# A change to a kernel

A Trainium2 kernel in raw Bass. Each change is traced through the code before it is run; then its result is given, and at the end why.

## The kernel

This version passes the check below. Parts that the changes do not touch are left out, as marked.

~~~python
import concourse.bass as bass
import concourse.mybir as mybir
import numpy as np
from contextlib import ExitStack
B, F, D, DENSE = 2048, 40, 64, 16
N1, N2 = 512, 256
P128 = 128
SIZES = (512, 512, 512, 512)
GROUPS = len(SIZES)
GB = max(SIZES)
FIRST_ROW = [sum(SIZES[:_g]) for _g in range(GROUPS)]
TILES = [_s // P128 for _s in SIZES]
PAIRS = F // 2
JP = 4
J0 = PAIRS - JP
B_ROWS = 16
B_PAIRS = 2 * B_ROWS * 2 * JP
# ... lines 18 to 40 stand in the diff
            out.append((a_items[a], False))
            a, now = a + 1, now + A_US
        elif b_here <= now:
            out.append((b_items[i], False))
# ... lines 45 to 50 stand in the diff
        if i < len(b_items) and a >= a0 + apart * (i - i0) and b_items[i][1] >= a_items[a][1]:
            out.append((b_items[i], i % 6 != 5))
            i += 1
        else:
            out.append((a_items[a], False))
# ... lines 56 to 69 stand in the diff
GROUP_UNITS = [group_units(_g) for _g in range(GROUPS)]
# ... lines 71 to 81 stand in the diff
PART = 32
PART_ENDS = (QUADS - PART, QUADS)
# ... lines 84 to 90 stand in the diff
    return part, q - (PART_ENDS[part - 1] if part else 0)
def z_place(block, half):
    part, at = z_part(block // 4)
    return 32 * (block % 4) + at, 2 * part + half
# ... lines 95 to 116 left out
def on_act(i):
    if i < len(RAMP_SUMS):
        return RAMP_SUMS[i]
    return UNITS[B_AT[i]][1][1] == B_ROWS or i % 6 != 5
def on_pool(i):
    return i >= len(RAMP_SUMS) and not on_act(i)
def act_sums(i):
    return sum(on_act(x) for x in range(i))
def pool_sums(i):
    return sum(on_pool(x) for x in range(i))
# ... lines 127 to 133 stand in the diff
HALF = GB // 2
MLP_STEPS = N1 // P128 + N2 // P128 + 1
W_COLS, WB_COLS = 2 * D, 2 * JP * D
CHUNK, W_SLOTS = 10 * W_COLS, 3
def w_layout(g):
# ... lines 139 to 145 stand in the diff
            at += CHUNK - at % CHUNK
        place[item] = at
        at += cols
    return place, -(-at // CHUNK)
# ... lines 150 to 152 left out
W_SETS = [0, W_LOADS[0], W_LOADS[0] + W_LOADS[1]]
def w_of(n):
    g, unit = UNITS[n]
    at = W_PLACES[min(g, 1)][0][unit[:2] if unit[0] == "b" else unit]
# ... lines 157 to 162 stand in the diff
def cut_at(c, cut):
    if c < W_SLOTS:
        return 0
    first = W_LAST[c - W_SLOTS] + 1
    return min(first + W_APART * cut, W_FIRST[c] - 8) if cut else first
# ... lines 168 to 188 stand in the diff
    at = red_at((g + 1) * QUADS - 1)
    return at + 0.01 * (m + 1) if g == GROUPS - 1 else int(at) + 8.6 + MLP_APART * m
def pair_needed(step):
    return step[1] * PAIRS + PAIRS - 1 - UNITS[step[2]][1][1]
def mix_at(n):
    g, (_, k) = UNITS[n]
# ... lines 195 to 226 stand in the diff
            need = pair_needed(step)
            while pair <= need:
                while pair not in landed:
                    marks.append(None)
                    due = max(due, now) + GATHER_US + REST_US
                    pool = max(pool + GATHER_US, due)
                    if len(marks) == sum(gathers(m) for m in range(RUN_END, issued + 1)):
                        landed[issued] = pool + LAND_US
                        issued += 1
# ... lines 236 to 249 stand in the diff
            pool = max(pool, now) + SUM_US
        room = int(step_us(steps[at + 1]) / 1.9) if at + 1 < len(steps) else 0
        room = max(room, 1 + int((now - due) / SPACE_US[0]) if count["main"] < RAMP_UNITS else 0)
# ... lines 253 to 259 stand in the diff
                pool, due = max(pool + GATHER_US + PAUSE_US, now), due + SPACE_US[0]
            else:
                pool = max(pool + GATHER_US, now + 1.9 * extra)
                if extra + 1 >= room:
                    due = max(now + 1.9 * extra - 1.0, due) + SPACE_US[issued // PAIRS]
# ... lines 265 to 269 left out
PE_STEPS, GATHER_MARKS, POOL_SUMS = schedule()
TR_UNIT, _units = [], 0
for _s in PE_STEPS:
    if _s[0] == "main":
# ... lines 274 to 280 stand in the diff
    steps += [(TR_UNIT[min(r + 1, JP - 1)] + 0.30005 + 0.00001 * r, ("vn", 0, r)) for r in range(JP)]
    steps += [(red_at(g * QUADS + end - 1) + 0.00001, ("z", g, p)) for g in range(GROUPS)
# ... lines 283 to 288 stand in the diff
ACT_STEPS = act_order()
Z_STEPS = [s for s in ACT_STEPS if s[0] in ("z", "zb")]
Z_COUNT = {s: n + 1 for n, s in enumerate(Z_STEPS)}
def z_tiles(step):
# ... lines 293 to 299 stand in the diff
    AX = mybir.AxisListType
    ctx = ExitStack()
    with ctx:
        def sb(name, shape, dt=fp32):
# ... lines 304 to 310 stand in the diff
        PB = sb("PB", [P128, PB_SLOTS, 2, WB_COLS])
        zB = sb("zB", [P128, GB // P128, B_PAIRS + REST_COLS])
        z = sb("z", [P128, ZT, GB])
        w1s = sb("w1s", [P128, ZT, N1])
        w2s = sb("w2s", [P128, N1 // P128, N2])
        w3s = sb("w3s", [P128, N2 // P128])
        b1s = sb("b1s", [P128, N1 // P128])
# ... lines 318 to 323 stand in the diff
        ranks = sb("ranks", [P128, HOT_TILES])
        rest = sb("rest", [P128, 512])
        Ups = ctx.enter_context(nc.psum_tensor("Ups", [P128, U_SLOTS, 2, 512], fp32))
        Zps = ctx.enter_context(nc.psum_tensor("Zps", [P128, 2, 512], fp32))
        idx_loaded = sem("idx_loaded")
        idx_rest = sem("idx_rest")
        rested = sem("rested")
        consts_loaded = sem("consts_loaded")
        ranks_made = sem("ranks_made")
        ids_loaded = [sem(f"ids_loaded{n}") for n in range(2)]
        ids_zeroed = sem("ids_zeroed")
        ids_spread = sem("ids_spread")
        hot_loaded = [sem(f"hot_loaded{n}") for n in range(JP)]
        hot_made = sem("hot_made")
        hot_read = sem("hot_read")
        back_done = sem("back_done")
        vn_done = sem("vn_done")
        ident_zeroed = sem("ident_zeroed")
        ident_ready = sem("ident_ready")
        sel_zeroed = sem("sel_zeroed")
        sel_ready = sem("sel_ready")
        gathered = [sem(f"gathered{n}") for n in range(STAGE_SLOTS)]
        natural = [sem(f"natural{n}") for n in range(JP)]
        wf_loaded = [sem(f"wf_loaded{n}") for n in range(W_SLOTS)]
        dense_loaded = sem("dense_loaded")
        tr_done = sem("tr_done")
        main_done = sem("main_done")
        red_done = sem("red_done")
        ztr_done = sem("ztr_done")
        mlp_done = sem("mlp_done")
        mul_done = sem("mul_done")
        sums_act = sem("sums_act")
        sums_dve = sem("sums_dve")
# ... lines 357 to 362 stand in the diff
        z_done = sem("z_done")
        mlp_out = sem("mlp_out")
        y_written = sem("y_written")
        block = ctx.enter_context(nc.Block())
        def wait(eng, s, value):
            if value > 0:
                eng.wait_ge(s, value)
        def natural_rows(m, t):
            g, r = divmod(m, PAIRS)
# ... lines 372 to 386 stand in the diff
            j = 2 * (JP - 1 - r) + f
            table = tables[ORDER[2 * J0 + j]].rearrange("(p k) e -> p (k e)", k=HOT_TILES)
            for rows in (slice(0, HOT_CUT), slice(HOT_CUT, HOT_ROWS)):
                eng.dma_start(V[rows, HOT_TABLES + j, :], table[rows, :]).then_inc(hot_loaded[r], 16)
        @block.sync
        def _(sp):
            sp.dma_start(idx[:, :TILES[0], :], ids[:, :TILES[0], :]).then_inc(idx_loaded, 16)
            for r in range(JP):
                j = 2 * (JP - 1 - r)
                if r < 2:
                    ends = (j, j + 2) if r == 0 else (0, j + 2)
                    sp.wait_ge(ids_zeroed, r + 1)
# ... lines 399 to 404 stand in the diff
                g, (_, k) = UNITS[n]
                a, rows = A_INDEX[n], SIZES[g]
                wait_v(sp, g * PAIRS + PAIRS - 1 - k)
                wait(sp, red_done, quads_before(a))
                lo, hi = slice(0, D), slice(D, 2 * D)
                for to, b, source, at in ((hi, 0, hi, k), (lo, 0, lo, k + 1), (lo, 1, hi, k + 2), (hi, 1, lo, k + 3)):
                    sp.dma_start(P[to, a % P_SLOTS, b, :rows], V[source, v_slot(g, at), :rows]
                                 ).then_inc(mixed[D_AT.index(n) % 2], 16)
            for c, (group, load) in enumerate(CHUNKS):
                while mixes < len(D_AT) and mix_at(D_AT[mixes]) < cut_at(c, 0):
# ... lines 415 to 422 stand in the diff
                        (w3s[:, :], w3),
                        (b1s[:, :], b1),
                        (b2s[:, :], b2),
                    ):
                        sp.dma_start(dst, src).then_inc(consts_loaded, 16)
                for g in range(GROUPS):
                    if c == w_of(J_LAST[g])[0] + 4:
                        t0, at = FIRST_ROW[g] // P128, B_PAIRS + REST_PAIRS
                        wait(sp, ztr_done, 2 * g)
                        sp.wait_ge(rest_zeroed, 1)
                        sp.dma_start(zB[:, :TILES[g], at:at + DENSE], dense[:, t0:t0 + TILES[g], :]
                                     ).then_inc(dense_loaded, 16)
                x = W_SETS[min(group, 1)] + load
                for cut in range(W_CUTS):
                    at = cut * CHUNK // W_CUTS
                    while mixes < len(D_AT) and mix_at(D_AT[mixes]) < cut_at(c, cut):
# ... lines 439 to 445 stand in the diff
            for n in D_AT[mixes:]:
                mix(n)
            sp.wait_ge(y_written, 16 * GROUPS)
        @block.gpsimd
        def _(pool):
# ... lines 451 to 458 left out
            marks, rests, issued, summed = iter(GATHER_MARKS), 0, 0, 0
            def row_sums(i):
# ... lines 461 to 463 left out
                pool.wait_ge(mul_done, n + 1)
                wait(pool, ztr_done, 2 * g)
# ... lines 466 to 473 left out
                pool.tensor_tensor(zB[:, t, at:at + 4 * JP], p[:, :, 0], p[:, :, 1], ALU.add).then_inc(sums_pool, 1)
            for m in range(JP, GROUPS * PAIRS):
                g, r = divmod(m, PAIRS)
                if m == PAIRS:
# ... lines 478 to 485 stand in the diff
                            summed += 1
                        issued += m >= RUN_END
# ... lines 488 to 504 stand in the diff
        def _(act):
            for r in range(JP):
                hot_table(act, r, 0)
            for step in ACT_STEPS:
                kind, g, x = step
                if kind == "sum":
# ... lines 511 to 514 left out
                    if x == 0:
                        act.wait_ge(mul_done, n + 1)
                        wait(act, ztr_done, 2 * group)
                    p = PB[:, g % PB_SLOTS, b, D * j:D * j + D]
                    last = act.activation(p, p, ACT.Copy, accum_out=zB[:, t, at:at + 1])
                    if x == 2 * j_fields(k) - 1:
                        last.then_inc(sums_act, 1)
                    continue
                rows = SIZES[g]
                if kind == "v":
                    slot = U_AT[("tr", g, x)] % U_SLOTS
                    act.wait_ge(tr_done, x + 1)
                    act.copy(V[:, v_slot(g, PAIRS - 1 - x), :rows], Ups[:, slot, 0, :rows]).then_inc(v_done, 1)
                elif kind == "vn":
                    slot = U_AT[("back", 0, x)] % U_SLOTS
                    at = P128 * (JP - 1 - x)
# ... lines 531 to 537 stand in the diff
                    if g and 2 * x == H2:
                        act.wait_ge(y_written, 16 * g)
                    act.copy(z[:, 2 * x:2 * x + 2, :rows], Zps[:, :, :rows]).then_inc(z_done, 1)
                elif kind == "zb":
                    slot = U_AT[("ztr", g, x)] % U_SLOTS
# ... lines 543 to 545 left out
                    if x:
                        act.copy(z[:, ZT - 1, :HALF], Ups[:, slot, 0, :HALF]).then_inc(z_done, 1)
                    else:
                        act.copy(z[:, ZB_TILE:ZB_TILE + 2, :rows], Ups[:, slot, :, :rows]).then_inc(z_done, 1)
                else:
                    slot = U_AT[("mlp", g, x)] % U_SLOTS
# ... lines 552 to 561 left out
                    else:
                        act.copy(z[:, H2, :P128], out[:, :P128]).then_inc(mlp_out, 1)
                        act.wait_ge(mlp_out, (g + 1) * MLP_STEPS)
                        act.dma_start(y[FIRST_ROW[g]:FIRST_ROW[g] + rows, :].rearrange("(t n) o -> t (n o)", n=P128),
# ... lines 566 to 573 stand in the diff
            dve.wait_ge(sel_zeroed, 1)
            dve.memset(sel[:, 31:32], 1.0).then_inc(sel_ready, 1)
            dve.wait_ge(ranks_made, 1)
            for r in range(JP):
# ... lines 578 to 584 left out
                for x in range(HOT_TILES):
                    n = HOT_TILES * r + x
                    before, last = divmod(n - HOT_SLOTS, HOT_TILES)
                    if n >= HOT_SLOTS and last == HOT_TILES - 1:
                        dve.wait_ge(tr_done, before + 1)
                    elif n >= HOT_SLOTS:
                        dve.wait_ge(hot_read, (HOT_TILES - 1) * before + last + 1)
                    dve.tensor_scalar(hot(n), V[:HOT_ROWS, j:j + 2, :].bitcast(i32), ranks[:HOT_ROWS, x:x + 1], None,
                                      ALU.is_equal).then_inc(hot_made, 1)
            def row_sums(n):
# ... lines 595 to 597 left out
                dve.wait_ge(mul_done, n + 1)
                wait(dve, ztr_done, 2 * g)
# ... lines 600 to 602 left out
                                  ).then_inc(sums_dve, 1)
            owed, copied = None, PAIRS
            for n in range(TOTAL):
                while copied < GROUPS * PAIRS and TR_UNIT[copied] < n:
# ... lines 607 to 623 stand in the diff
                    elif i >= 0 and on_pool(i):
                        dve.wait_ge(sums_pool, pool_sums(i + 1))
                    elif i >= 0:
                        dve.wait_ge(sums_dve, dve_sums(i + 1))
                    if B_INDEX[n] == 0:
# ... lines 629 to 635 stand in the diff
                    if unit[0] == "d":
                        v = p
                        mix, turn = D_AT.index(n) % 2, D_AT.index(n) // 2
                        dve.wait_ge(mixed[mix], 16 * 4 * (turn + 1))
                    else:
                        jp = v_slot(g, unit[2])
                        v = V[:, jp:jp + 1, :rows].to_broadcast([P128, 2, rows])
                        wait(dve, red_done, quads_before(A_INDEX[n]))
                    dve.tensor_tensor(p, Ups[:, slot, :, :rows], v, ALU.mult).then_inc(mul_done, 1)
# ... lines 645 to 651 stand in the diff
            pe.wait_ge(ident_ready, 1)
            pe.wait_ge(sel_ready, 1)
            def wait_slot(step):
                at = U_AT[step] - U_SLOTS
                if at < 0:
                    return
                kind, g, x = U_USES[at]
                if kind == "main":
                    pe.wait_ge(mul_done, x + 1)
                elif kind == "tr":
# ... lines 662 to 667 stand in the diff
                    pe.wait_ge(mlp_out, g * MLP_STEPS + x + 1)
# ... lines 669 to 674 stand in the diff
                if kind == "tr" and (g, x) < (0, JP):
                    j = HOT_TABLES + 2 * (JP - 1 - x)
                    pe.wait_ge(hot_loaded[x], 16 * 4)
                    for c in range(HOT_TILES):
                        n = HOT_TILES * x + c
                        pe.wait_ge(hot_made, n + 1)
                        for f in range(2):
                            last = pe.matmul(Ups[D * f:D * f + D, slot, 0, :], V[:HOT_ROWS, j + f, D * c:D * c + D],
                                             hot(n)[:, f, :], start=c == 0, stop=c == HOT_TILES - 1)
# ... lines 684 to 689 stand in the diff
                        last = pe.transpose(Ups[:, slot, 0, P128 * t:P128 * (t + 1)],
                                            V[:, v_slot(0, PAIRS - 1 - x), P128 * t:P128 * (t + 1)], ident[:, :])
# ... lines 692 to 698 stand in the diff
                elif kind == "main":
                    unit = UNITS[x][1]
                    k = unit[1]
                    c, at = w_of(x)
                    pe.wait_ge(wf_loaded[c % W_SLOTS], 16 * W_CUTS * (c // W_SLOTS + 1))
                    wait_v(pe, g * PAIRS + PAIRS - 1 - k)
                    for strip in range(4):
                        out = slice(32 * strip, 32 * strip + 32)
                        for b in range(2):
                            rows = slice(D * b, D * b + D)
                            if unit[0] == "b":
                                r0 = P128 * unit[2] + 32 * strip
                                cols = D * j_fields(k)
                                last = pe.matmul(Ups[out, slot, b, :cols], V[rows, v_slot(g, k), r0:r0 + 32],
                                                 wf[rows, c % W_SLOTS, at:at + cols], start=True, stop=True)
                            else:
                                bank, pair = b, k
                                if unit[0] == "d":
                                    bank = int(b == strip // 2)
                                    pair = k + 2 * bank + b
                                last = pe.matmul(Ups[out, slot, bank, :size],
                                                 wf[rows, c % W_SLOTS, at + 32 * strip:at + 32 * strip + 32],
                                                 V[rows, v_slot(g, pair), :size], start=True, stop=True)
                    last.then_inc(main_done, 1)
                elif kind == "red":
                    part, at = z_part(x)
                    units = quad_units(g * QUADS + x)
                    pe.wait_ge(mul_done, units[-1] + 1)
                    if at == 0:
                        copied = ("z", g, part - 1) if part else ("z", g - 1, len(PART_ENDS) - 1)
                        wait(pe, z_done, Z_COUNT.get(copied, 0))
# ... lines 730 to 737 left out
                    last.then_inc(red_done, 1)
                elif kind == "ztr":
                    end = B0[g] + TILES[g] if x else B0[g + 1]
                    pe.wait_ge(sums_act, act_sums(end))
                    wait(pe, sums_dve, dve_sums(end))
                    wait(pe, sums_pool, pool_sums(end))
# ... lines 744 to 753 left out
                    last.then_inc(ztr_done, 1)
                elif x < 4:
# ... lines 756 to 767 left out
                    for b in range(2):
                        rows = slice(D * b, D * b + D)
                        last = pe.matmul(Ups[:, slot, b, :HALF], w1s[rows, ZT - 1, cols], z[rows, ZT - 1, :HALF],
                                         start=False, stop=True)
                    last.then_inc(mlp_done, 1)
                elif x < 6:
                    for k in range(4):
                        if x == 4:
                            pe.wait_ge(mlp_out, g * MLP_STEPS + k + 1)
                        last = pe.matmul(Ups[:, slot, 0, :size], w2s[:, k, P128 * (x - 4):P128 * (x - 3)],
                                         h1[:, k, :size], start=k == 0, stop=k == 3)
                    last.then_inc(mlp_done, 1)
                else:
                    for k in range(2):
                        pe.wait_ge(mlp_out, g * MLP_STEPS + 5 + k)
                        for t in range(TILES[g]):
                            last = pe.matmul(Ups[32 * t:32 * t + 1, slot, 0, :P128], w3s[:, k:k + 1],
                                             z[:, H2 + k, P128 * t:P128 * (t + 1)], start=k == 0, stop=k == 1)
                    last.then_inc(mlp_done, 1)
def kernel(**inputs):
    import concourse.bacc as bacc
    from concourse.bass_utils import run_bass_kernel_spmd
    W = np.asarray(inputs["L0_rec_W"])
    W1 = np.asarray(inputs["W_top1"])
    first = {}
    for i in range(F):
        first[i] = sum(F - 1 - a for a in range(i)) - i - 1
# ... lines 795 to 800 stand in the diff
        for item, at in places.items():
            at += W_SETS[g] * CHUNK
            if item[0] == "b":
                for b in range(2):
                    for j in range(j_fields(item[1])):
                        n, swapped = pair(2 * item[1] + b, F - j_fields(item[1]) + j)
                        wu[b, :, at + D * j:at + D * j + D] = W[n].T if swapped else W[n]
            else:
                for _, half, i, j, turned, rows in unit_pairs(item):
                    n, swapped = pair(i, j)
                    wu[rows, :, at + D * half:at + D * half + D] = W[n].T if turned != swapped else W[n]
    for n, item in enumerate(A_ITEMS):
        for block, half, i, j, _, _ in unit_pairs(item):
# ... lines 814 to 823 left out
    arrays = {
# ... lines 825 to 829 left out
        "w1": w1,
        "b1": np.ascontiguousarray(np.asarray(inputs["b_top1"]).reshape(-1, P128).T),
        "w2": np.ascontiguousarray(inputs["W_top2"]),
# ... lines 833 to 845 stand in the diff
~~~

## The check

Each version is built for the chip and then run in the instruction-level simulator with its race detector on. The run must end, and the outputs must be finite and agree with the reference within bounds. A version can fail by a data race, a semaphore race, a deadlock, NaN or inf, wrong values, a read of memory that it has not written, or a refusal by the build. The simulator fills memory that was never written with NaN and refuses most reads of bytes that still belong to an earlier tile. The race detector takes semaphore waits and drains, with what follows from them, as order. Queue order serves between TensorE's matmuls and transposes, except in the row-tile case below; on another engine it does not order a compute instruction's write after an earlier compute instruction's read, whatever the distance. It also counts as data races, when nothing orders them, two engines on one PSUM bank and 32-partition quadrant, reads included; two matmuls from different row tiles of one tiling mode into one bank and quadrant; and two Pool instructions in which different Q7 cores both read or both write the same 16 partitions, the cores being counted from each operand's start partition. A wait on an engine's compute instruction covers its earlier compute instructions. Most reads of SBUF or PSUM bytes last written under another tensor's name are refused, padding included.

## Change 1, to the kernel above

~~~diff
--- before.py
+++ after.py
@@ -18,23 +18,33 @@
 B_KEYS = B_ROWS + 1
 REST_PAIRS, REST_COLS = 4 * (JP - 1), D
 ORDER = list(range(F))
-for _a, _b in ((31, 35), (23, 36), (21, 39)):
-    ORDER[_a], ORDER[_b] = _b, _a
+T_KEYS, T_VOCAB = (11, 7), (1000, 1000)
+T_COLS, V_COLS = 2 * JP * D, 2 * JP * D + D
+T_TILES = [-(-_v // P128) for _v in T_VOCAB]
+TABS = [(_i, _x) for _i, _n in enumerate(T_TILES) for _x in range(_n)]
+ROWS = ("b", "t")
+for _a, _b in ((31, 35), (23, 36), (21, 39), (22, 7), (23, 8), (15, 20)):
+    ORDER[_a], ORDER[_b] = ORDER[_b], ORDER[_a]
 HOT_ROWS, HOT_TILES, HOT_CUT = 125, 8, 112
-HOT_IDS, HOT_TABLES = J0, J0 + 2 * JP
+V_RING = 20
+HOT_IDS, HOT_TABLES = V_RING - 2 * JP, V_RING - 4 * JP
 def row_items(k):
     last = J0 if k < B_KEYS else PAIRS
-    out = [("b", k)] if k < B_KEYS else []
+    out = [("t" if k in T_KEYS else "b", k)] if k < B_KEYS else []
     out += [("a", k, jp) for jp in range(last - 1, k, -1)]
     return out + ([("d", k)] if k % 4 == 0 else [])
 A_US, DVE_US, ACT_US, HOT_US = 1.33, 1.15, 3.83, 42.0
-RAMP_TO, A_LAST = 10, 8
-def ramp_units(a_items, b_items):
+RAMP_TO, A_LAST, T_LATER, T_APART, B_APART = 8, 8, 2.0, 2, 1.95
+def ramp_units(a_items, row_units):
     here = {k: max(HOT_US, 14.0 + 10.4 * (J0 - k)) for k in range(PAIRS)}
+    b_items, t_items = [u for u in row_units if u[0] == "b"], [u for u in row_units if u[0] == "t"]
     out, a, i, now, act = [], 0, 0, HOT_US, HOT_US
     while a_items[a][1] >= RAMP_TO:
         a_here, b_here = here[a_items[a][1]], here[b_items[i][1]]
-        if b_here <= now and act <= now + DVE_US:
+        if t_items and here[t_items[0][1]] + T_LATER <= now and act <= now + DVE_US:
+            out.append((t_items.pop(0), True))
+            act, now = max(act, now + DVE_US) + ACT_US, now + DVE_US
+        elif b_here <= now and act <= now + DVE_US:
             out.append((b_items[i], True))
             i, act, now = i + 1, max(act, now + DVE_US) + ACT_US, now + DVE_US
         elif a_here <= now:
@@ -45,6 +55,7 @@
             i, now = i + 1, now + 2 * DVE_US
         else:
             now = min(a_here, b_here)
+    out += [(u, True) for u in t_items]
     a0, i0 = a, i
     apart = (len(a_items) - A_LAST - a0) / (len(b_items) - i0)
     while a < len(a_items) or i < len(b_items):
@@ -56,14 +67,18 @@
             a += 1
     return out
 def group_units(g):
-    a_items = [item for k in reversed(range(PAIRS)) for item in row_items(k) if item[0] != "b"]
-    b_items = [("b", k, t) for k in reversed(range(B_KEYS)) for t in range(TILES[g])]
+    a_items = [item for k in reversed(range(PAIRS)) for item in row_items(k) if item[0] not in ROWS]
+    b_items = [("t" if k in T_KEYS else "b", k, t) for k in reversed(range(B_KEYS)) for t in range(TILES[g])]
     if g == 0:
         return [item for item, _ in ramp_units(a_items, b_items)]
-    out, i = [], 0
+    t_items, b_items = [u for u in b_items if u[0] == "t"], [u for u in b_items if u[0] == "b"]
+    out, i, due = [], 0, 0.0
     for a, item in enumerate(a_items):
         out.append(item)
-        while i < len(b_items) and a >= 2 + 1.74 * i:
+        if t_items and item[1] <= t_items[0][1] and a >= due:
+            out.append(t_items.pop(0))
+            due = a + T_APART
+        while i < len(b_items) and a >= 2 + B_APART * i:
             out.append(b_items[i])
             i += 1
     return out
@@ -71,11 +86,12 @@
 U0 = [sum(len(_u) for _u in GROUP_UNITS[:_g]) for _g in range(GROUPS + 1)]
 UNITS = [(_g, _u) for _g in range(GROUPS) for _u in GROUP_UNITS[_g]]
 TOTAL = len(UNITS)
-A_AT = [_n for _n in range(TOTAL) if UNITS[_n][1][0] != "b"]
-B_AT = [_n for _n in range(TOTAL) if UNITS[_n][1][0] == "b"]
+A_AT = [_n for _n in range(TOTAL) if UNITS[_n][1][0] not in ROWS]
+B_AT = [_n for _n in range(TOTAL) if UNITS[_n][1][0] in ROWS]
+MAINS = [sum(UNITS[_x][1][0] != "t" for _x in range(_n)) for _n in range(TOTAL + 1)]
 A_INDEX = {_n: _a for _a, _n in enumerate(A_AT)}
 B_INDEX = {_n: _b for _b, _n in enumerate(B_AT)}
-A_ITEMS = [_u for _u in GROUP_UNITS[0] if _u[0] != "b"]
+A_ITEMS = [_u for _u in GROUP_UNITS[0] if _u[0] not in ROWS]
 A_COUNT = len(A_ITEMS)
 QUADS = (A_COUNT + 1) // 2
 D_AT = [_n for _n in range(TOTAL) if UNITS[_n][1][0] == "d"]
@@ -84,7 +100,7 @@
 ZB_TILE = 2 * len(PART_ENDS)
 ZT = ZB_TILE + 3
 H2 = ZB_TILE - 2
-RAMP_SUMS = [_act for _u, _act in ramp_units(A_ITEMS, [_u for _u in GROUP_UNITS[0] if _u[0] == "b"]) if _u[0] == "b"]
+RAMP_SUMS = [_act for _u, _act in ramp_units(A_ITEMS, [_u for _u in GROUP_UNITS[0] if _u[0] in ROWS]) if _u[0] in ROWS]
 B0 = [sum(B_KEYS * _t for _t in TILES[:_g]) for _g in range(GROUPS + 1)]
 def z_part(q):
     part = sum(q >= end for end in PART_ENDS)
@@ -127,7 +143,7 @@
 def dve_sums(i):
     return i - act_sums(i) - pool_sums(i)
 def v_slot(g, k):
-    return 2 * J0 + k - J0 if k >= J0 else g % 2 * J0 + k
+    return V_RING + k - J0 if k >= J0 else (J0 * g + J0 - 1 - k) % V_RING
 U_SLOTS, P_SLOTS, PB_SLOTS, STAGE_SLOTS = 3, 8, 3, 4
 HOT_SLOTS = P_SLOTS
 LAG = 3
@@ -139,7 +155,7 @@
     at, place = 0, {}
     for unit in GROUP_UNITS[g]:
         item = unit[:2] if unit[0] == "b" else unit
-        if item in place:
+        if unit[0] == "t" or item in place:
             continue
         cols = D * j_fields(item[1]) if item[0] == "b" else W_COLS
         if at % CHUNK + cols > CHUNK:
@@ -157,6 +173,8 @@
     return sum(W_LOADS[:g]) + at // CHUNK, at % CHUNK
 W_LAST, W_FIRST = {}, {}
 for _n in range(TOTAL):
+    if UNITS[_n][1][0] == "t":
+        continue
     W_LAST[w_of(_n)[0]] = _n
     W_FIRST.setdefault(w_of(_n)[0], _n)
 W_CUTS, W_APART, CONSTS_AT = 4, 2, W_SLOTS + 6
@@ -168,21 +186,41 @@
 J_LAST = [max(_n for _n in range(TOTAL) if UNITS[_n][0] == _g and UNITS[_n][1][1] >= J0) for _g in range(GROUPS)]
 def gathers(m):
     return 0 if m < JP else 2 * TILES[m // PAIRS]
-def stage_index(m):
-    g, r = divmod(m, PAIRS)
-    return g * (PAIRS - JP) + r - JP
+def from_table(m):
+    return PAIRS - 1 - m % PAIRS in T_KEYS
+STAGED = [_m for _m in range(GROUPS * PAIRS) if _m % PAIRS >= JP and not from_table(_m)]
+STAGE_INDEX = {_m: _x for _x, _m in enumerate(STAGED)}
+TABLED = [_m for _m in range(GROUPS * PAIRS) if from_table(_m)]
 def ring_count(m):
     g, r = divmod(m, PAIRS)
     if r < JP:
         return sum(gathers(x * PAIRS + r) for x in range(g + 1))
-    return sum(gathers(x) for x in range(m + 1)
-               if x % PAIRS >= JP and (stage_index(m) - stage_index(x)) % STAGE_SLOTS == 0)
+    return sum(gathers(x) for x in STAGED[STAGE_INDEX[m] % STAGE_SLOTS:STAGE_INDEX[m] + 1:STAGE_SLOTS])
+def pair_units(m):
+    g, r = divmod(m, PAIRS)
+    return [n for n in B_AT if UNITS[n][0] == g and UNITS[n][1][1] == PAIRS - 1 - r]
+def table_before(m):
+    x = TABLED.index(m)
+    return TABLED[x - 1] if x else None
 RUN_END, TIES_US, RAMP_UNITS = JP + 4, 40.0, 60
-HOT_STEPS = [("tr", 0, 0)] + [s for _r in range(1, JP) for s in (("tr", 0, _r), ("back", 0, _r - 1))] + [("back", 0, JP - 1)]
+HOT_TABS, TAB_FROM, TAB_APART = 8, 2.2, 3.0
+def hot_steps():
+    out, done = [], 0
+    for r in range(JP):
+        out.append(("tr", 0, r))
+        if r:
+            out.append(("back", 0, r - 1))
+        while done * JP < HOT_TABS * (r + 1):
+            out.append(("tab", 0, done))
+            done += 1
+    return out + [("back", 0, JP - 1)]
+HOT_STEPS = hot_steps()
 MLP_APART = 10
 def red_at(q):
     late = 1 if q % QUADS == PART_ENDS[0] else 0
     return min(quad_units(q)[-1] + LAG + 0.1 + late, TOTAL - 0.4 + 0.0001 * q)
+def tab_at(n):
+    return TAB_FROM + TAB_APART * (n - HOT_TABS)
 def ztr_at(g, x):
     return B_AT[B0[g + 1] - 1] + 7.2 - 8 * x
 def mlp_at(g, m):
@@ -195,32 +233,44 @@
     free = quads_before(A_INDEX[n])
     return max(n - 4, TR_UNIT[g * PAIRS + PAIRS - 1 - k] + 0.31, red_at(free - 1) + 0.01 if free else 0)
 def tr_before(m):
-    before = stage_index(m) - STAGE_SLOTS
-    if m % PAIRS < JP or before < 0:
+    if m % PAIRS < JP:
         return 0
-    return before // (PAIRS - JP) * PAIRS + before % (PAIRS - JP) + JP + 1
-def stage_free(m, transposed):
-    return transposed >= tr_before(m) and (m % PAIRS or m < 2 * PAIRS or transposed >= 0)
+    if from_table(m):
+        return 0 if table_before(m) is None else table_before(m) + 1
+    before = STAGE_INDEX[m] - STAGE_SLOTS
+    return 0 if before < 0 else STAGED[before] + 1
+def stage_free(m, transposed, units):
+    last = pair_units(table_before(m))[-1] + 4 if from_table(m) and table_before(m) is not None else 0
+    return transposed >= tr_before(m) and units >= last
+def v_before(m):
+    g, r = divmod(m, PAIRS)
+    if r < JP:
+        return J_LAST[g - 1] + 1 if g else 0
+    back = r - JP - V_RING + J0 * g
+    return U0[back // J0 + 1] if back >= 0 else 0
 SUM_US = 3.0
-STEP_US = {"main": 0.885, "red": 0.885, "tr": 0.65, "ztr": 1.0}
+STEP_US = {"main": 0.885, "red": 0.885, "tr": 0.65, "ztr": 1.0, "tab": 0.885}
 GATHER_US, PAUSE_US, REST_US, LAND_US = 1.25, 0.2, 0.6, 6.0
 SPACE_US = (1.5, 1.6, 1.7, 1.8)
 def step_us(step):
     if step[0] == "mlp":
         return 6.15 if step[2] < 4 else 3.6 if step[2] < 6 else 0.7
+    if step[0] == "main" and UNITS[step[2]][1][0] == "t":
+        return 0.0
     return STEP_US[step[0]]
 def schedule():
     steps = [(n, ("main", UNITS[n][0], n)) for n in range(TOTAL)]
     steps += [(red_at(q), ("red", *divmod(q, QUADS))) for q in range(GROUPS * QUADS)]
     steps += [(ztr_at(g, x), ("ztr", g, x)) for g in range(GROUPS) for x in range(2)]
     steps += [(mlp_at(g, m), ("mlp", g, m)) for g in range(GROUPS) for m in range(MLP_STEPS)]
+    steps += [(tab_at(n), ("tab", 0, n)) for n in range(HOT_TABS, len(TABS))]
     steps = [s for _, s in sorted(steps, key=lambda x: x[0])]
     landed, end = {}, 5.0
     for m in range(RUN_END):
         end += gathers(m) * GATHER_US
         landed[m] = end + 2.2
     owed, sums = [], []
-    out, marks, count, now, due, pair = list(HOT_STEPS), [], {"main": 0, "red": 0, "mlp": 0, "ztr": 0}, HOT_US, TIES_US, JP
+    out, marks, count, now, due, pair = list(HOT_STEPS), [], {"main": 0, "red": 0, "mlp": 0, "ztr": 0, "tab": 0}, HOT_US, TIES_US, JP
     issued, pool = RUN_END, end
     for at, step in enumerate(steps):
         if step[0] == "main":
@@ -236,14 +286,14 @@
                 now = max(now, landed[pair]) + STEP_US["tr"] + (1.3 if pair == need else 0)
                 out.append(("tr", *divmod(pair, PAIRS)))
                 pair += 1
-        if pair < issued and landed[pair] <= now and (pair < 2 * PAIRS or count["main"] >= U0[pair // PAIRS - 1] + 4):
+        if pair < issued and landed[pair] <= now and count["main"] >= v_before(pair) + (4 if pair >= PAIRS else 0):
             out.append(("tr", *divmod(pair, PAIRS)))
             now += STEP_US["tr"]
             pair += 1
         out.append(step)
         now += step_us(step)
         count[step[0]] += 1
-        if step[0] == "main" and UNITS[step[2]][1][0] == "b" and on_pool(B_INDEX[step[2]]):
+        if step[0] == "main" and UNITS[step[2]][1][0] in ROWS and on_pool(B_INDEX[step[2]]):
             owed.append((now + 2.0, B_INDEX[step[2]]))
         while owed and owed[0][0] <= now:
             sums.append((owed.pop(0)[1], len(marks)))
@@ -253,7 +303,7 @@
         if due > now + (0.9 if room > 1 else 0):
             continue
         for extra in range(max(room, 1)):
-            if issued == GROUPS * PAIRS or step[0] == "ztr" or not stage_free(issued, pair):
+            if issued == GROUPS * PAIRS or step[0] in ("ztr", "tab") or not stage_free(issued, pair, count["main"]):
                 break
             marks.append(None if extra else (step[0], count[step[0]]))
             if count["main"] < RAMP_UNITS:
@@ -274,7 +324,7 @@
         _units += 1
     elif _s[0] == "tr":
         TR_UNIT.append(_units - 0.5 + 0.0001 * len(TR_UNIT))
-U_USES = [s for s in PE_STEPS if s[0] != "red"]
+U_USES = [s for s in PE_STEPS if s[0] != "red" and not (s[0] == "main" and UNITS[s[2]][1][0] == "t")]
 U_AT = {s: k for k, s in enumerate(U_USES)}
 def act_order():
     steps = [(TR_UNIT[m] + 0.3, ("v", 0, m)) for m in range(PAIRS)]
@@ -283,6 +333,8 @@
               for p, end in enumerate(PART_ENDS)]
     steps += [(B_AT[i] + 1.5 + 0.2 * j, ("sum", i, j)) for i in range(len(B_AT)) if on_act(i)
               for j in range(2 * j_fields(UNITS[B_AT[i]][1][1]))]
+    steps += [(TR_UNIT[n * JP // HOT_TABS] + 0.30004 if n < HOT_TABS else tab_at(n) + 0.00001, ("tab", 0, n))
+              for n in range(len(TABS))]
     steps += [(ztr_at(g, x) + 0.00001, ("zb", g, x)) for g in range(GROUPS) for x in range(2)]
     steps += [(mlp_at(g, m) + 0.00001, ("mlp", g, m)) for g in range(GROUPS) for m in range(MLP_STEPS)]
     return [s for _, s in sorted(steps, key=lambda x: x[0])]
@@ -293,7 +345,7 @@
     if step[0] == "z":
         return (2 * step[2], 2 * step[2] + 1)
     return () if step[2] else (ZB_TILE, ZB_TILE + 1)
-def build(nc, ids, ids_hot, tables, dense, w_units, w1, b1, w2, b2, w3, y):
+def build(nc, ids, ids_hot, tables, dense, w_units, w1, b1, w2, b2, w3, y, t_in, t_rows):
     fp32, i32 = mybir.dt.float32, mybir.dt.int32
     ALU = mybir.AluOpType
     ACT = mybir.ActivationFunctionType
@@ -304,7 +356,7 @@
             return ctx.enter_context(nc.sbuf_tensor(name, shape, dt))
         def sem(name):
             return ctx.enter_context(nc.semaphore(name))
-        V = sb("V", [P128, 2 * J0 + JP, GB])
+        V = sb("V", [P128, V_RING + JP, GB])
         VN = sb("VN", [P128, 2, GB // P128, WB_COLS])
         wf = sb("wf", [P128, W_SLOTS, CHUNK])
         P = sb("P", [P128, P_SLOTS, 2, GB])
@@ -318,6 +370,7 @@
         b2s = sb("b2s", [P128, N2 // P128])
         h1 = sb("h1", [P128, N1 // P128, GB])
         stage = sb("stage", [P128, STAGE_SLOTS, GB // P128, P128])
+        UT = sb("UT", [P128, GB // P128 * 2 * V_COLS + P128])
         idx = sb("idx", [P128, B // P128, F], i32)
         ident = sb("ident", [P128, P128])
         sel = sb("sel", [P128, 63])
@@ -357,6 +410,12 @@
         sums_pool = sem("sums_pool")
         halved = sem("halved")
         rest_zeroed = sem("rest_zeroed")
+        tab_loaded = [sem(f"tab_loaded{n}") for n in range(len(T_KEYS))]
+        tab_done = sem("tab_done")
+        tab_copied = sem("tab_copied")
+        tab_stored = [sem(f"tab_stored{n}") for n in range(4)]
+        rows_stored = sem("rows_stored")
+        tabled = [sem(f"tabled{n}") for n in range(GB // P128)]
         v_done = sem("v_done")
         v_copied = sem("v_copied")
         mixed = [sem(f"mixed{n}") for n in range(2)]
@@ -372,15 +431,32 @@
             if r < JP:
                 at = P128 * (JP - 1 - r)
                 return VN[:, g % 2, t, at:at + P128]
-            return stage[:, stage_index(m) % STAGE_SLOTS, t, :]
+            if from_table(m):
+                at = 2 * V_COLS * t + T_COLS
+                return UT[:, at:at + P128]
+            return stage[:, STAGE_INDEX[m] % STAGE_SLOTS, t, :]
         def wait_v(eng, m):
             if m < PAIRS:
                 eng.wait_ge(v_done, m + 1)
             else:
                 eng.wait_ge(v_copied, m - PAIRS + 1)
-        def landed(m):
+        def landed(m, t):
             r = m % PAIRS
-            return natural[r] if r < JP else gathered[stage_index(m) % STAGE_SLOTS]
+            return natural[r] if r < JP else tabled[t] if from_table(m) else gathered[STAGE_INDEX[m] % STAGE_SLOTS]
+        def wait_landed(eng, m):
+            if from_table(m):
+                for t in range(TILES[m // PAIRS]):
+                    eng.wait_ge(tabled[t], 16 * 2 * (TABLED.index(m) + 1))
+            else:
+                eng.wait_ge(landed(m, 0), 16 * ring_count(m))
+        def table_in(i):
+            return w1s[:, :, :].rearrange("p k n -> p (k n)")[:, 1792 * (i % 2):1792 * (i % 2) + 1792]
+        def table_out(n):
+            at = 2 * (n % 2)
+            return h1[:, at:at + 2, :] if n % 4 < 2 else z[:, 2 + at:4 + at, :]
+        def wait_stored(eng, tiles):
+            for x in range(4):
+                wait(eng, tab_stored[x], 16 * 2 * len(range(x, tiles, 4)))
         def hot(n):
             return P[:HOT_ROWS, n % HOT_SLOTS, :, :]
         def hot_table(eng, r, f):
@@ -399,6 +475,14 @@
                     sp.dma_start(V[0:P128:32, HOT_IDS + ends[0]:HOT_IDS + ends[1], :].bitcast(i32),
                                  ids_hot[ends[0]:ends[1], :].partition_broadcast(4)).then_inc(ids_loaded[r], 16)
                 hot_table(sp, r, 1)
+                if r == 0:
+                    for i in range(min(2, len(T_KEYS))):
+                        cols = T_COLS + P128 * T_TILES[i]
+                        sp.dma_start(table_in(i)[:, :cols], t_in[i]).then_inc(tab_loaded[i], 16)
+            for i, k in enumerate(T_KEYS):
+                for f in range(2):
+                    sp.dma_start(t_rows[i][f][:, T_COLS * (1 - f):T_COLS * (1 - f) + D],
+                                 tables[ORDER[2 * k + f]][:, :]).then_inc(rows_stored, 16)
             sp.dma_start(idx[:, TILES[0]:, :], ids[:, TILES[0]:, :]).then_inc(idx_rest, 16)
             mixes = 0
             def mix(n):
@@ -415,8 +499,9 @@
                     mix(D_AT[mixes])
                     mixes += 1
                 if c >= W_SLOTS:
-                    sp.wait_ge(main_done, cut_at(c, 0))
+                    sp.wait_ge(main_done, MAINS[cut_at(c, 0)])
                 if c == CONSTS_AT:
+                    sp.wait_ge(tab_done, len(TABS))
                     for dst, src in (
                         (w1s[:, :, :], w1),
                         (w2s[:, :, :], w2.rearrange("(k p) n -> p k n", p=P128)),
@@ -439,7 +524,7 @@
                         mix(D_AT[mixes])
                         mixes += 1
                     if c >= W_SLOTS and cut:
-                        sp.wait_ge(main_done, cut_at(c, cut))
+                        sp.wait_ge(main_done, MAINS[cut_at(c, cut)])
                     sp.dma_start(wf[:, c % W_SLOTS, at:at + CHUNK // W_CUTS],
                                  w_units[:, x * CHUNK + at:x * CHUNK + at + CHUNK // W_CUTS]
                                  ).then_inc(wf_loaded[c % W_SLOTS], 16)
@@ -478,8 +563,14 @@
                     pool.wait_ge(idx_rest, 16)
                 if r == 0 and g > 1:
                     pool.wait_ge(mul_done, U0[g - 1])
+                if m == TABLED[0]:
+                    pool.wait_ge(rows_stored, 16 * 2 * len(T_KEYS))
+                if g == 0 and from_table(m):
+                    wait_stored(pool, sum(T_TILES[:T_KEYS.index(PAIRS - 1 - r) + 1]))
                 wait(pool, tr_done, tr_before(m))
                 for t in range(TILES[g]):
+                    if from_table(m) and table_before(m) is not None:
+                        pool.wait_ge(mul_done, pair_units(table_before(m))[t] + 1)
                     for f in range(2):
                         while m >= RUN_END and summed < len(POOL_SUMS) and POOL_SUMS[summed][1] <= issued:
                             row_sums(POOL_SUMS[summed][0])
@@ -488,17 +579,23 @@
                         mark = next(marks) if m >= RUN_END else None
                         if mark:
                             kind, count = mark
+                            count = MAINS[count] if kind == "main" else count
                             pool.wait_ge({"main": main_done, "red": red_done, "mlp": mlp_done}[kind], count)
                         elif m >= RUN_END:
                             rests += 1
                             pool.memset(rest[:, :] if m >= PAIRS else rest[:, :P128], 0.0).then_inc(rested, 1)
                             pool.wait_ge(rested, rests)
                         field = ORDER[2 * (PAIRS - 1 - r) + f]
+                        if from_table(m):
+                            at = V_COLS * (2 * t + f)
+                            to, rows = UT[:, at:at + V_COLS], t_rows[T_KEYS.index(PAIRS - 1 - r)][f]
+                        else:
+                            to, rows = natural_rows(m, t)[:, D * f:D * f + D], tables[field]
                         pool.indirect_dma_start(
-                            out=natural_rows(m, t)[:, D * f:D * f + D], out_offset=None, in_=tables[field][:, :],
+                            out=to, out_offset=None, in_=rows[:, :],
                             in_offset=bass.IndirectOffsetOnAxis(
                                 ap=idx[:, FIRST_ROW[g] // P128 + t, field:field + 1], axis=0),
-                        ).then_inc(landed(m), 16)
+                        ).then_inc(landed(m, t), 16)
             for i, _ in POOL_SUMS[summed:]:
                 row_sums(i)
         @block.scalar
@@ -531,7 +628,23 @@
                     act.wait_ge(back_done, x + 1)
                     act.copy(VN[:, 0, :, at:at + P128],
                              Ups[:, slot, 0, :].rearrange("p (t e) -> p t e", e=P128)).then_inc(vn_done, 1)
+                elif kind == "tab":
+                    i, tile = TABS[x]
+                    slot = U_AT[step] % U_SLOTS
+                    act.wait_ge(tab_done, x + 1)
+                    wait(act, tab_stored[x % 4], 16 * 2 * (x // 4))
+                    act.copy(table_out(x), Ups[:, slot, :, :]).then_inc(tab_copied, 1)
+                    act.wait_ge(tab_copied, x + 1)
+                    ids_here = min(P128, T_VOCAB[i] - P128 * tile)
+                    for f in range(2):
+                        act.dma_start(t_rows[i][f][P128 * tile:P128 * tile + ids_here, D * f:D * f + T_COLS],
+                                      table_out(x)[:ids_here, f, :]).then_inc(tab_stored[x % 4], 16)
+                    if i + 2 < len(T_KEYS) and tile == T_TILES[i] - 1:
+                        cols = T_COLS + P128 * T_TILES[i + 2]
+                        act.dma_start(table_in(i + 2)[:, :cols], t_in[i + 2]).then_inc(tab_loaded[i + 2], 16)
                 elif kind == "z":
+                    if g == 0 and x == 0:
+                        wait_stored(act, len(TABS))
                     act.wait_ge(red_done, g * QUADS + PART_ENDS[x])
                     if g:
                         act.wait_ge(mlp_done, (g - 1) * MLP_STEPS + 4)
@@ -566,8 +679,8 @@
                                       z[0:P128:32, H2, :P128]).then_inc(y_written, 16)
         @block.vector
         def _(dve):
-            first = HOT_TABLES - 2
-            dve.memset(V[:, first:HOT_TABLES, :], 0.0).then_inc(ids_zeroed, 1)
+            first = HOT_IDS + 2 * JP - 2
+            dve.memset(V[:, first:first + 2, :], 0.0).then_inc(ids_zeroed, 1)
             dve.memset(V[:, HOT_IDS:first, :], 0.0).then_inc(ids_zeroed, 1)
             dve.memset(zB[:, :, B_PAIRS:], 0.0).then_inc(rest_zeroed, 1)
             dve.memset(sel[:, :], 0.0).then_inc(sel_zeroed, 1)
@@ -607,17 +720,18 @@
                     g, r = divmod(copied, PAIRS)
                     slot = U_AT[("tr", g, r)] % U_SLOTS
                     dve.wait_ge(tr_done, copied + 1)
-                    if r < JP:
-                        dve.wait_ge(mul_done, J_LAST[g - 1] + 1)
-                    elif g > 1:
-                        dve.wait_ge(mul_done, U0[g - 1])
+                    wait(dve, mul_done, v_before(copied))
                     dve.tensor_copy(V[:, v_slot(g, PAIRS - 1 - r), :SIZES[g]], Ups[:, slot, 0, :SIZES[g]]
                                     ).then_inc(v_copied, 1)
                     copied += 1
                 g, unit = UNITS[n]
-                rows, slot, k = SIZES[g], U_AT[("main", g, n)] % U_SLOTS, unit[1]
-                dve.wait_ge(main_done, n + 1)
-                if unit[0] == "b":
+                rows, k = SIZES[g], unit[1]
+                if unit[0] == "t":
+                    dve.wait_ge(tabled[unit[2]], 16 * 2 * (TABLED.index(g * PAIRS + PAIRS - 1 - k) + 1))
+                else:
+                    slot = U_AT[("main", g, n)] % U_SLOTS
+                    dve.wait_ge(main_done, MAINS[n + 1])
+                if unit[0] in ROWS:
                     i = B_INDEX[n] - PB_SLOTS
                     if i >= 0 and on_act(i):
                         dve.wait_ge(sums_act, act_sums(i + 1))
@@ -629,7 +743,10 @@
                         dve.wait_ge(vn_done, JP)
                     cols = D * j_fields(k)
                     v = VN[:, g % 2, unit[2]:unit[2] + 1, WB_COLS - cols:].to_broadcast([P128, 2, cols])
-                    dve.tensor_tensor(PB[:, B_INDEX[n] % PB_SLOTS, :, :cols], Ups[:, slot, :, :cols], v, ALU.mult
+                    at = 2 * V_COLS * unit[2]
+                    u = UT[:, at:at + 2 * T_COLS + 2 * P128].rearrange("p (b c) -> p b c", b=2)[:, :, :cols]
+                    dve.tensor_tensor(PB[:, B_INDEX[n] % PB_SLOTS, :, :cols],
+                                      u if unit[0] == "t" else Ups[:, slot, :, :cols], v, ALU.mult
                                       ).then_inc(mul_done, 1)
                 else:
                     p = P[:, A_INDEX[n] % P_SLOTS, :, :rows]
@@ -645,7 +762,7 @@
                 if owed is not None:
                     row_sums(owed)
                 owed = None
-                if unit[0] == "b" and not on_act(B_INDEX[n]) and not on_pool(B_INDEX[n]):
+                if unit[0] in ROWS and not on_act(B_INDEX[n]) and not on_pool(B_INDEX[n]):
                     owed = n
         @block.tensor
         def _(pe):
@@ -662,6 +779,8 @@
                     wait_v(pe, g * PAIRS + x)
                 elif kind == "back":
                     pe.wait_ge(vn_done, x + 1)
+                elif kind == "tab":
+                    pe.wait_ge(tab_copied, x + 1)
                 elif kind == "ztr":
                     pe.wait_ge(z_done, Z_COUNT[("zb", g, x)])
                 else:
@@ -669,6 +788,8 @@
             for step in PE_STEPS:
                 kind, g, x = step
                 size = SIZES[g]
+                if kind == "main" and UNITS[x][1][0] == "t":
+                    continue
                 if kind != "red":
                     wait_slot(step)
                     slot = U_AT[step] % U_SLOTS
@@ -684,6 +805,16 @@
                         if c < HOT_TILES - 1:
                             last.then_inc(hot_read, 1)
                     last.then_inc(tr_done, 1)
+                elif kind == "tab":
+                    i, tile = TABS[x]
+                    pe.wait_ge(tab_loaded[i], 16)
+                    for strip in range(4):
+                        out, at = slice(32 * strip, 32 * strip + 32), T_COLS + P128 * tile + 32 * strip
+                        for f in range(2):
+                            rows = slice(D * f, D * f + D)
+                            last = pe.matmul(Ups[out, slot, f, :], table_in(i)[rows, at:at + 32], table_in(i)[rows, :T_COLS],
+                                             start=True, stop=True)
+                    last.then_inc(tab_done, 1)
                 elif kind == "back":
                     pe.wait_ge(v_done, x + 1)
                     for t in range(TILES[0]):
@@ -692,7 +823,7 @@
                     last.then_inc(back_done, 1)
                 elif kind == "tr":
                     m = g * PAIRS + x
-                    pe.wait_ge(landed(m), 16 * ring_count(m))
+                    wait_landed(pe, m)
                     for t in range(TILES[g]):
                         last = pe.transpose(Ups[:, slot, 0, P128 * t:P128 * (t + 1)], natural_rows(m, t), ident[:, :])
                     last.then_inc(tr_done, 1)
@@ -795,6 +926,15 @@
     def pair(a, b):
         i, j = min(ORDER[a], ORDER[b]), max(ORDER[a], ORDER[b])
         return first[i] + j, ORDER[a] > ORDER[b]
+    t_in = []
+    for k, rows, tiles in zip(T_KEYS, T_VOCAB, T_TILES):
+        both = np.zeros((2, D, T_COLS + P128 * tiles), W.dtype)
+        for f in range(2):
+            for j in range(2 * JP):
+                n, swapped = pair(2 * k + f, 2 * J0 + j)
+                both[f, :, D * j:D * j + D] = W[n].T if swapped else W[n]
+            both[f, :, T_COLS:T_COLS + rows] = np.asarray(inputs[f"tbl_{ORDER[2 * k + f]}"]).T
+        t_in.append(both.reshape(P128, -1))
     wu = np.zeros((2, D, W_SETS[-1] * CHUNK), W.dtype)
     w1 = np.zeros((P128, ZT, N1), W1.dtype)
     for g, (places, _) in enumerate(W_PLACES):
@@ -833,13 +973,17 @@
         "b2": np.ascontiguousarray(np.asarray(inputs["b_top2"]).reshape(-1, P128).T),
         "w3": np.ascontiguousarray(np.asarray(inputs["W_top3"]).reshape(-1, P128).T),
     }
+    for i, both in enumerate(t_in):
+        arrays[f"t_in{i}"] = both
     for f in range(F):
         arrays[f"tbl_{f}"] = np.ascontiguousarray(inputs[f"tbl_{f}"])
     nc = bacc.Bacc("TRN2", target_bir_lowering=False, num_devices=1)
     t = {k: nc.dram_tensor(k, a.shape, mybir.dt.from_np(a.dtype), kind="ExternalInput").ap()
          for k, a in arrays.items()}
     y = nc.dram_tensor("y", [B, 1], mybir.dt.float32, kind="ExternalOutput").ap()
+    t_rows = [[nc.dram_tensor(f"t_rows{i}_{f}", [rows, V_COLS], mybir.dt.float32).ap() for f in range(2)]
+              for i, rows in enumerate(T_VOCAB)]
     build(nc, t["ids"], t["ids_hot"], [t[f"tbl_{f}"] for f in range(F)], t["dense"], t["w_units"], t["w1"], t["b1"],
-          t["w2"], t["b2"], t["w3"], y)
+          t["w2"], t["b2"], t["w3"], y, [t[f"t_in{i}"] for i in range(len(T_KEYS))], t_rows)
     r = run_bass_kernel_spmd(nc, [arrays], core_ids=[0])
     return r.results[0]["y"]
~~~

### Trace

1. Diff in order.
 - Constants: T_KEYS, T_COLS=512, V_COLS=576, 16 TABS, six ORDER swaps, V_RING=20, HOT_IDS=12, HOT_TABLES=4.
 - Unit lists: "t" units for k=11 and k=7; MAINS counts non-t units.
 - `v_slot` becomes a ring; `w_layout` and W_LAST skip "t".
 - STAGED/TABLED, `tr_before`, `stage_free`, `v_before`, HOT_STEPS with "tab" steps, U_USES without t mains.
 - New buffer UT, 13 semaphores, DRAM t_rows; scratch views over w1s, h1 and z.
 - SP loads t_in and copies table rows. Pool gathers from t_rows. ACT evacuates and stores tab tiles. DVE multiplies from UT. PE gains "tab". The host builds t_in.

2. Space and shapes. V shrinks from 36 to 24 slots, −24576 B per partition. UT adds (4·2·576+128)·4 = 18944 B. The net falls. Listed semaphores come to about 64, under the 256 on the core, of which some are reserved.

3. Ring against the hot regions. Group 0: `J0 * g + J0 - 1 - k` gives k=15→0, k=11→4, k=0→15; k≥16 sits at 20..23. Hot tables are slots 4..11, hot ids 12..19. Does ACT overwrite a table still in use? Pair m=8 writes slot 4 after `act.wait_ge(tr_done, x + 1)` with value 9. PE finished hot steps tr 0..3 before that, each behind `hot_made`. Closed, also for the ids that DVE read. The memset start `HOT_IDS + 2 * JP - 2` is 18, its old relative place.

4. Ring reuse. Group 1, k=15: slot 16, back=−4, no wait; that slot held only ids, and DVE's `tr_done` wait covers their readers. k=11: slot 0, back=0, so mul_done ≥ U0[1], every group 0 unit. Group 2, k=15: slot 12, back=12, U0[1]; its earlier holder is group 0 k=3. Group 2 k=11: back=16, U0[2]. Group 3, k=0: back=43, U0[3]. Mix DMA reads are covered because "d" units wait `mixed` before mul_done. Could DVE wait on its own future? v_before ≤ U0[g], and unforced transposes need v_before+4 mains, while forced ones belong to units n ≥ U0[g]. No.

5. Table matmul. K=64 rows of w1s, strips of 32 outputs, f=0 into bank 0 and f=1 into bank 1, 512 columns each. Row tiles never share a bank. table_in uses 512+128·8=1536 of 1792 columns; 2·1792=3584=7·512 fits w1s. The bytes are loaded and read under w1s. The real w1 overwrites them after `sp.wait_ge(tab_done, len(TABS))` at chunk 9. Is that a cycle? Tab 15 stands at 2.2+21=23.2 units and chunk 9 serves units far later. No cycle.

6. Hot order with three U slots. PE: tr0,tab0,tab1,tr1,back0,tab2,tab3,tr2,back1,tab4,tab5,tr3,back2,tab6,tab7,back3. ACT: v0,tab0,tab1,v1,tab2,tab3,vn0,v2,tab4,tab5,vn1,v3,tab6,tab7,vn2,vn3. tab3 (use 6) needs v1; tr2 (use 7) needs vn0, which follows tab3; tab7 (use 14) needs v3; back3 (use 15) needs vn2. Each is available.

7. Later tabs: ACT runs tab at n+0.2 ahead of v for a tr that PE placed between main n and the tab (v at n+0.8). Could tab's slot wait need such a v? At most two such transposes fit, one before a red and one before the tab, so use j−3 is older. This holds even if main n is "t", since transposes before it give v at n−0.2. No cycle.

8. Scratch output. Tiles go to h1[0:2], h1[2:4], z[2:4], z[4:6]. Reuse waits `tab_stored[x % 4]` at 32·(x//4), two DMAs of 16 each. The DMA waits `tab_copied`. The first z step waits all stores (128 on each semaphore), and later z, zb and h1 writes follow it on ACT. Pool's wait of 64 for tiles 0..7 cannot be met early: tile 8 is stored only after ACT itself sees 64.

9. t_rows and UT layout. f=0 rows: U in 0..511, table in 512..575. f=1: table in 0..63, U in 64..575. Tile 7 stores 1000−896=104 rows, so all 1000 rows are written. In UT, tile t holds U0 at 0..511, natural rows at 512..639, U1 at 640..1151. The view `(b c)` with c=640 reads 0..511 and 640..1151; for t=3 it ends at 3456+1280=4736, the tensor's size. The spare 128 columns are sliced off. Host blocks W or W.T use `pair(2k+f, 32+j)`, as for "b".

10. Gather ordering. m=8 waits rows_stored 64 and tiles 0..7; m=12 waits all 16. UT tile t is reused after tr_done of the previous tabled pair and mul_done of its t unit, covering PE and DVE reads. `tabled[t]` reaches 32·(index+1), and the next increments follow both consumers. Staged pairs: m=9 is index 4, waiting tr_done 5 for m=4's slot.

11. Does dropping `main_done` for t units lose an order? DVE reads VN too. In group 0 `vn_done` is waited at B_INDEX 0; in later groups DVE's own tr_done waits in the copy loop cover the natural gathers. PB reuse keeps the sums waits. Four adjacent t units: ACT's first sum of i+3 follows all sums of i, fitting three PB slots.

12. Counts of main_done. SP's cuts use `MAINS[cut_at(...)]`, DVE `MAINS[n + 1]`, pool marks `MAINS[count]`. Slot waits use mul_done, still incremented every unit. wait_slot knows "tab". No printed wait keeps the old count.

13. Unit lists. There are 128 A items and 60 b units. The last b needs a ≥ 2+1.95·59=117.05, so all are emitted. t units of k=11 start near a=11, the k=7 row near a=34, so the reuse spacing holds. RAMP_SUMS passes row units in output order, but each kind keeps its suborder, so the recomputation agrees.

14. ORDER: fields at 22, 23, 14, 15 become 7, 8, 14, 20. ORDER is now a 3-cycle in part, but printed uses go only from position to field. The vocabulary sizes of those four tables are not printed; T_VOCAB fits only if they are 1000. Lines 814 to 823 are left out.

15. Weighing: no fault was found. The riskiest access is the UT gather over tiles that PE and DVE read, closed by `pool.wait_ge(mul_done, pair_units(table_before(m))[t] + 1)` together with `tr_before`. What remains is unprinted sizes and the long schedule. The forecast is a pass.

Verdict before the run: it passes the check (chance of passing: 80 in 100).

### Result

The version passed the check.

## Why change 1 passed

A near version deadlocked:

~~~text
DeadlockException: Deadlock detected!
simulate(): machine quiescent with 18 timeline(s) still parked — deadlock:
  Core 0: PE waits for PL, PL waits for DVE, DVE waits for PE.
  Core 0: PE is stuck at I-11586 (EventSemaphore, just before kernel.py:819): tabled0 (Sem153) is 32 and must be >= 64. PL I-1027 (DMACopy, kernel.py:585) would add 16, but comes 2 instructions after I-1023, where PL is stuck; 13 more instructions would add to it.
  Core 0: PL is stuck at I-1023 (Memset, kernel.py:577): mul_done (Sem138) is 42 and must be >= 56. DVE I-8261 (TensorTensor, kernel.py:752) would add 1, but comes 1 instruction after I-8260, where DVE is stuck; 741 more instructions would add 
~~~

From that version to this one:

~~~diff
--- before.py
+++ after.py
@@ -19,10 +19,10 @@
 REST_PAIRS, REST_COLS = 4 * (JP - 1), D
 ORDER = list(range(F))
-T_KEYS, T_VOCAB = (11, 8), (1000, 1000)
+T_KEYS, T_VOCAB = (11, 7), (1000, 1000)
 T_COLS, V_COLS = 2 * JP * D, 2 * JP * D + D
 T_TILES = [-(-_v // P128) for _v in T_VOCAB]
 TABS = [(_i, _x) for _i, _n in enumerate(T_TILES) for _x in range(_n)]
 ROWS = ("b", "t")
-for _a, _b in ((31, 35), (23, 36), (21, 39), (22, 7), (23, 8), (16, 14), (17, 20)):
+for _a, _b in ((31, 35), (23, 36), (21, 39), (22, 7), (23, 8), (15, 20)):
     ORDER[_a], ORDER[_b] = ORDER[_b], ORDER[_a]
 HOT_ROWS, HOT_TILES, HOT_CUT = 125, 8, 112
@@ -35,11 +35,15 @@
     return out + ([("d", k)] if k % 4 == 0 else [])
 A_US, DVE_US, ACT_US, HOT_US = 1.33, 1.15, 3.83, 42.0
-RAMP_TO, A_LAST = 10, 8
-def ramp_units(a_items, b_items):
+RAMP_TO, A_LAST, T_LATER, T_APART, B_APART = 8, 8, 2.0, 2, 1.95
+def ramp_units(a_items, row_units):
     here = {k: max(HOT_US, 14.0 + 10.4 * (J0 - k)) for k in range(PAIRS)}
+    b_items, t_items = [u for u in row_units if u[0] == "b"], [u for u in row_units if u[0] == "t"]
     out, a, i, now, act = [], 0, 0, HOT_US, HOT_US
     while a_items[a][1] >= RAMP_TO:
         a_here, b_here = here[a_items[a][1]], here[b_items[i][1]]
-        if b_here <= now and act <= now + DVE_US:
+        if t_items and here[t_items[0][1]] + T_LATER <= now and act <= now + DVE_US:
+            out.append((t_items.pop(0), True))
+            act, now = max(act, now + DVE_US) + ACT_US, now + DVE_US
+        elif b_here <= now and act <= now + DVE_US:
             out.append((b_items[i], True))
             i, act, now = i + 1, max(act, now + DVE_US) + ACT_US, now + DVE_US
@@ -52,4 +56,5 @@
         else:
             now = min(a_here, b_here)
+    out += [(u, True) for u in t_items]
     a0, i0 = a, i
     apart = (len(a_items) - A_LAST - a0) / (len(b_items) - i0)
@@ -67,8 +72,12 @@
     if g == 0:
         return [item for item, _ in ramp_units(a_items, b_items)]
-    out, i = [], 0
+    t_items, b_items = [u for u in b_items if u[0] == "t"], [u for u in b_items if u[0] == "b"]
+    out, i, due = [], 0, 0.0
     for a, item in enumerate(a_items):
         out.append(item)
-        while i < len(b_items) and a >= 2 + 1.74 * i:
+        if t_items and item[1] <= t_items[0][1] and a >= due:
+            out.append(t_items.pop(0))
+            due = a + T_APART
+        while i < len(b_items) and a >= 2 + B_APART * i:
             out.append(b_items[i])
             i += 1
~~~

The risk lies in UT reuse. Before gathering the second tabled pair, Pool runs `pool.wait_ge(mul_done, pair_units(table_before(m))[t] + 1)`, so the four k=11 "t" units must precede any unit that needs that pair transposed. The forced path in `schedule` (`while pair not in landed`) does not consult `stage_free`; unit order must guarantee this.

In the near version table units queued among the "b" units. k=11 sat behind 20 others, and the awaited value 56 puts its first unit at index 55. mul_done stopped at 42. Recounting, 26 A items precede row k=8, and tracing the near `ramp_units` puts 16 row units before that row too, so unit 42 is the first A unit needing k=8. PE waited for tabled0 ≥ 64 (second pair, k=8), Pool for mul_done ≥ 56, DVE for PE: a cycle.

Here `ramp_units` pops "t" units ahead of the others once `here[11]` + 2 = 68 is reached and `act` allows, and `out += [(u, True) for u in t_items]` emits the rest before any A unit below `RAMP_TO` = 8; the second key is now 7. In later groups `due = a + T_APART` puts k=11 after A items 11, 13, 15 and 17, before k=7 starts at 34. The old pace reached k=11 only at item 37, after k=8 at 26 (not run).

On a chip. No chip run of this version is shown, and a pass in the simulator leaves that open.

The trace in hindsight. The forecast was right. Step 15 named the deciding wait, but as protection of UT's data; that the same wait can close a PE, Pool, DVE cycle was never tested. Step 13 gave the spacing (11 against 34) only for groups 1 to 3 and called it reuse spacing. For group 0, where the near version stuck, it checked only suborder, not that every k=11 "t" unit precedes the first unit needing k=7. Step 7 named two places for a transpose without showing that no other step falls between main n and the tab. Step 14 rested on unprinted vocabulary sizes and left-out lines; the pass settles that doubt for these inputs, as it does step 2's semaphore count.

To carry over. When a change makes a gather reuse a buffer only after named consumer units, check in every group, the first included, that those units precede the first unit that needs the new gather, along scheduling paths that skip the readiness test too.
